# A change to a kernel

A Trainium2 kernel in raw Bass. Each change is traced through the code before it is run; then its result is given, and at the end why.

## The inputs

The reference program's inputs, by name, type and shape:

~~~text
x: float32 [32, 32, 512]
ctx_768: float32 [32, 257, 384]
mask_BxS_bk0: bool [32, 32]
L0_xattn_Wq: float32 [512, 512]
L0_xattn_Wkv: float32 [1024, 384]
L0_attn_Wq: float32 [512, 1024]
L0_attn_bq: float32 [1024]
L0_attn_Wk: float32 [512, 1024]
L0_attn_bk: float32 [1024]
L0_attn_Wv: float32 [512, 1024]
L0_attn_bv: float32 [1024]
L0_attn_Wb: float32 [512, 16]
L0_attn_bb: float32 [16]
L0_attn_Wfd: float32 [512, 16]
L0_attn_bfd: float32 [16]
L0_attn_fast_decay_bias: float32 [16]
L0_attn_Wsd: float32 [512, 16]
L0_attn_bsd: float32 [16]
L0_attn_slow_decay_bias: float32 [16]
L0_attn_Wfg: float32 [512, 16]
L0_attn_bfg: float32 [16]
L0_attn_Wsg: float32 [512, 16]
L0_attn_bsg: float32 [16]
L0_attn_Wg: float32 [512, 1024]
L0_attn_bg: float32 [1024]
L0_attn_onorm_w: float32 [64]
L0_attn_Wo: float32 [1024, 512]
L0_attn_bo: float32 [512]
L0_attn_resonance_flux: float32 []
L0_ffn_router_w: float32 [512, 8]
L0_ffn_gate_proj: float32 [8, 512, 1408]
L0_ffn_up_proj: float32 [8, 512, 1408]
L0_ffn_down_proj: float32 [8, 1408, 512]
~~~

## The kernel

This version passes the check below. Parts that the changes do not touch are left out, as marked.

~~~python
from contextlib import ExitStack
# ... lines 2 to 7 stand in the diff
AX = mybir.AxisListType
P = 128
B, N, C = 32, 32, 512
TOK = B * N
NT = TOK // P
BT = P // N
KC = C // P
M, CY = 257, 384
KY = CY // P
HX, DX = 16, 32
HG = P // DX
H, DK = 16, 64
HC = H * DK // P
HALF = TOK // 2
TH = HALF // P
BH = B // 2
SG = BH * H // P
BS = P // H
E, F = 8, 1408
FC = F // P
NG = 5
EPS = 1e-5
class Chain:
    def __init__(self, eng, sem):
        self.eng, self.sem, self.n, self.base = eng, sem, 0, 0
    def link(self, ins):
        self.n += 1
        ins.then_inc(self.sem, 1)
        self.eng.wait_ge(self.sem, self.base + self.n)
def layer_norm(nc, tag, x_nat, xnT, ident, psum, row_scale=None, residual_T=None, before=None, after=None):
    with ExitStack() as ctx:
        sb = lambda name, shape: ctx.enter_context(nc.sbuf_tensor(tag + name, shape, F32))
        sem = lambda name: ctx.enter_context(nc.semaphore(tag + name))
        stats, mv = sb("stats", [P, NT, 6]), sb("mv", [P, NT, 2])
        var, std, rs = sb("var", [P, NT]), sb("std", [P, NT]), sb("rs", [P, NT])
        xn = sb("xn", [P, NT, C])
        own, added, res_ready, var_ready, std_ready = sem("own"), sem("added"), sem("res"), sem("varr"), sem("stdr")
        xn_ready, tr_done, copied = sem("xnr"), sem("tr"), sem("cp")
        b = before or {}
        with nc.Block() as block:
            @block.sync
            def _(sp):
                if "sync" in b:
                    b["sync"](sp)
            @block.gpsimd
            def _(pool):
                if "gpsimd" in b:
                    b["gpsimd"](pool)
            @block.vector
            def _(dve):
                ch = Chain(dve, own)
                if "vector" in b:
                    b["vector"](dve, ch)
                for t in range(NT):
                    if residual_T is not None:
                        dve.wait_ge(res_ready, t + 1)
                        nc.vector.tensor_tensor(x_nat[:, t, :], x_nat[:, t, :], psum[2 + t % 2], ALU.add).then_inc(added, 1)
                        dve.wait_ge(added, t + 1)
                    ins = nc.vector.bn_stats(stats[:, t, :], x_nat[:, t, :])
                ch.link(ins)
                for t in range(NT):
                    ins = nc.vector.bn_aggr(mv[:, t, :], stats[:, t, :])
                ch.link(ins)
                nc.vector.tensor_scalar(var[:, :], mv[:, :, 1], EPS, None, ALU.add).then_inc(var_ready, 1)
                dve.wait_ge(std_ready, 1)
                ch.link(nc.vector.reciprocal(rs[:, :], std[:, :]))
                if row_scale is not None:
                    ch.link(nc.vector.tensor_tensor(rs[:, :], rs[:, :], row_scale, ALU.mult))
                for t in range(NT):
                    nc.vector.tensor_scalar(xn[:, t, :], x_nat[:, t, :], mv[:, t, 0:1], rs[:, t:t + 1],
                                            ALU.subtract, ALU.mult).then_inc(xn_ready, 1)
            @block.scalar
            def _(act):
                act.wait_ge(var_ready, 1)
                nc.scalar.activation(std[:, :], var[:, :], ACT.Sqrt).then_inc(std_ready, 1)
                for t in range(NT):
                    act.wait_ge(tr_done, t + 1)
                    nc.scalar.copy(xnT[:, :, t * P:(t + 1) * P],
                                   psum[t % 2].rearrange("p (k n) -> p k n", k=KC)).then_inc(copied, 1)
            @block.tensor
            def _(pe):
                if "tensor" in b:
                    b["tensor"](pe)
                if residual_T is not None:
                    for t in range(NT):
                        if t >= 2:
                            pe.wait_ge(added, t - 1)
                        for k in range(KC):
                            mm = pe.transpose(psum[2 + t % 2][:, k * P:(k + 1) * P],
                                              residual_T[:, k, t * P:(t + 1) * P], ident[:, :])
                        mm.then_inc(res_ready, 1)
                for t in range(NT):
# ... lines 100 to 102 left out
                    for k in range(KC):
                        mm = pe.transpose(psum[t % 2][:, k * P:(k + 1) * P], xn[:, t, k * P:(k + 1) * P], ident[:, :])
                    mm.then_inc(tr_done, 1)
                if after is not None:
                    pe.wait_ge(copied, NT)
                    after(pe)
def cross_attention(nc, d, ps, ident, x_nat, xnT, mask_scale):
    with ExitStack() as ctx:
        sb = lambda name, shape: ctx.enter_context(nc.sbuf_tensor(name, shape, F32))
        sem = lambda name: ctx.enter_context(nc.semaphore(name))
        wq = sb("xa_wq", [P, KC, C])
        wkv = sb("xa_wkv", [P, KY, 2 * C])
        ctx_last = sb("ctx_last", [P, KY, B])
        v_last = sb("v_last", [B, C])
        block_mask = sb("block_mask", [P, HG, N])
        qT = sb("qT", [P, KC, TOK])
        oT = sb("oT", [P, KC, TOK])
        mask_u8 = ctx.enter_context(nc.sbuf_tensor("mask_u8", [P, NT], U8))
        x_in, w_in, consts, vl_done, vl_copied, vl_out = (sem("x_in"), sem("xw_in"), sem("consts"), sem("vl_done"),
                                                          sem("vl_copied"), sem("vl_out"))
        def load(sp):
            sp.dma_start(x_nat[:, :, :], d["x"].rearrange("(t p) c -> p t c", p=P)).then_inc(x_in, 16)
            sp.dma_start(mask_u8[:, :], d["mask"]).then_inc(x_in, 16)
            sp.dma_start(wkv[:, :, :], d["wkvT"].rearrange("(k p) n -> p k n", p=P)).then_inc(w_in, 16)
            sp.dma_start(ctx_last[:, :, :], d["ctx_last"].rearrange("(k p) n -> p k n", p=P)).then_inc(w_in, 16)
            sp.dma_start(wq[:, :, :], d["wqT"].rearrange("(k p) n -> p k n", p=P)).then_inc(w_in, 16)
            sp.wait_ge(w_in, 48)
            sp.wait_ge(vl_copied, 1)
            sp.dma_start(d["v_last"], v_last[:, :]).then_inc(vl_out, 16)
        def constants(pool):
# ... lines 133 to 135 left out
            nc.gpsimd.affine_select(out=ident[:, :], in_=ident[:, :], compare_op=ALU.not_equal, fill=1.0, base=0,
# ... lines 137 to 147 left out
        def last_values(pe):
            pe.wait_ge(w_in, 48)
            pe.wait_ge(consts, 2)
            for k in range(KY):
                mm = pe.matmul(ps[7][0:B, :], ctx_last[:, k, :], wkv[:, k, C:2 * C], start=(k == 0), stop=(k == KY - 1))
            mm.then_inc(vl_done, 1)
        layer_norm(nc, "n1_", x_nat, xnT, ident, ps, row_scale=mask_scale[:, :],
                   before={"sync": load, "gpsimd": constants, "vector": mask_rows, "tensor": last_values})
        q_done, q_copied = sem("q_done"), sem("q_copied")
        with nc.Block() as block:
            @block.tensor
            def _(pe):
                for i in range(2 * KC):
# ... lines 161 to 163 left out
                    for k in range(KC):
                        mm = pe.matmul(ps[i % 4], wq[:, k, c * P:(c + 1) * P], xnT[:, k, hf * HALF:(hf + 1) * HALF],
                                       start=(k == 0), stop=(k == KC - 1))
                    mm.then_inc(q_done, 1)
            @block.vector
            def _(dve):
                for i in range(2 * KC):
                    c, hf = i % KC, i // KC
                    dve.wait_ge(q_done, i + 1)
                    nc.vector.tensor_copy(qT[:, c, hf * HALF:(hf + 1) * HALF], ps[i % 4]).then_inc(q_copied, 1)
        attend(nc, d, ps, ident, wkv, block_mask, qT, oT, vl_out)
        layer_norm(nc, "n2_", x_nat, xnT, ident, ps, residual_T=oT)
def attend(nc, d, ps, ident, wkv, block_mask, qT, oT, vl_out):
    with ExitStack() as ctx:
        sb = lambda name, shape: ctx.enter_context(nc.sbuf_tensor(name, shape, F32))
        sem = lambda name: ctx.enter_context(nc.semaphore(name))
        ctxT = [sb(f"ctxT{s}", [P, KY, M]) for s in range(2)]
        kT = [sb(f"xkT{s}", [P, KC, M]) for s in range(2)]
        val = [sb(f"xv{s}", [P, 2, C]) for s in range(2)]
        v_tail = [sb(f"v_tail{s}", [1, C]) for s in range(2)]
        q_blocks = [sb(f"q_blocks{s}", [P, KC, HG, N]) for s in range(2)]
        prob = [sb(f"prob{s}", [P, KC, M]) for s in range(2)]
        probT = [sb(f"probT{s}", [P, 2, C]) for s in range(2)]
        probT_tail = [sb(f"probT_tail{s}", [1, C]) for s in range(2)]
# ... lines 188 to 190 left out
        ctx_in = [sem(f"ctx_in{s}") for s in range(2)]
        k_done, k_copied, v_done, v_copied = sem("k_done"), sem("k_copied"), sem("v_done"), sem("v_copied")
        s_done, max_done, exp_done, norm_done = sem("s_done"), sem("max_done"), sem("exp_done"), sem("norm_done")
        t_done, t_copied, o_done, o_taken, qb_done = sem("t_done"), sem("t_copied"), sem("o_done"), sem("o_taken"), sem("qb_done")
        recip_done, masked_done = sem("recip_done"), sem("masked_done")
        def batches(eng, step):
            step(0, 0, 0)
            with eng.Fori(0, B // 2 - 1) as i:
# ... lines 199 to 201 left out
        first = lambda b: isinstance(b, int) and b == 0
        with nc.Block() as block:
# ... lines 204 to 217 left out
            def _(pe):
                def keys_values(b, s, r):
                    pe.wait_ge(ctx_in[s], (r + 1) * 32)
                    for c in range(KC):
                        if not first(b):
                            pe.wait_ge(exp_done, (b - 1) * KC + c + 1)
                        for k in range(KY):
                            mm = pe.matmul(ps[c][:, 0:M], wkv[:, k, c * P:(c + 1) * P], ctxT[s][:, k, :],
                                           start=(k == 0), stop=(k == KY - 1))
                        mm.then_inc(k_done, 1)
                    if not (isinstance(b, int) and b < 2):
                        pe.wait_ge(t_copied, (b - 1) * 3)
                    for m in range(2):
                        for k in range(KY):
                            mm = pe.matmul(ps[4 + m], ctxT[s][:, k, m * P:(m + 1) * P], wkv[:, k, C:2 * C],
                                           start=(k == 0), stop=(k == KY - 1))
                        mm.then_inc(v_done, 1)
# ... lines 235 to 240 left out
                def apply(b, s, values_ahead):
                    pe.wait_ge(norm_done, b + 1)
                    for m in range(3):
# ... lines 244 to 246 left out
                        bank = [6, 4, 5][m]
                        for c in range(KC):
                            mm = pe.transpose(ps[bank][0:rows, c * P:(c + 1) * P], prob[s][:, c, m * P:m * P + rows],
                                              ident[:, :])
                        mm.then_inc(t_done, 1)
# ... lines 252 to 254 left out
                    for c in range(KC):
                        cols = slice(c * P, (c + 1) * P)
                        for m in range(2):
                            pe.matmul(ps[7][:, cols], val[s][:, m, cols], probT[s][:, m, cols], start=(m == 0), stop=False)
                        mm = pe.matmul(ps[7][:, cols], v_tail[s][:, cols], probT_tail[s][:, cols], start=False, stop=True)
                    mm.then_inc(o_done, 1)
# ... lines 261 to 265 left out
                with pe.Fori(0, B // 2 - 1) as i:
# ... lines 267 to 274 left out
            def _(act):
                def step(b, s, r):
                    for c in range(KC):
                        act.wait_ge(k_done, b * KC + c + 1)
                        nc.scalar.copy(kT[s][:, c, :], ps[c][:, 0:M]).then_inc(k_copied, 1)
                    if not (isinstance(b, int) and b < 2):
                        act.wait_ge(o_done, b - 1)
                    for m in range(2):
                        act.wait_ge(v_done, b * 2 + m + 1)
                        nc.scalar.copy(val[s][:, m, :], ps[4 + m]).then_inc(v_copied, 1)
# ... lines 285 to 290 left out
            def _(dve):
                def spread_queries(b, s):
                    if not (isinstance(b, int) and b < 2):
# ... lines 294 to 325 left out
                with dve.Fori(0, B // 2 - 1) as i:
# ... lines 327 to 333 left out
def project(nc, d, ps, ident, xnT, v_nat):
    with ExitStack() as ctx:
        sb = lambda name, shape: ctx.enter_context(nc.sbuf_tensor(name, shape, F32))
        sem = lambda name: ctx.enter_context(nc.semaphore(name))
# ... lines 338 to 342 left out
        kqT = sb("kqT", [P, HC, 2, HALF])
        vT = sb("vT", [P, HC, HALF])
        q_sq = [sb(f"q_sq{s}", [P, HALF]) for s in range(2)]
        gates = sb("gates", [NG * H, TOK])
        qq = sb("qq", [H, TOK])
        gram = [sb(f"gram{s}", [P, HC, 2, 3, N]) for s in range(2)]
        w_in = [sem(f"pw_in{n}") for n in "kqvg"]
        zeroed, consts, bias_done = sem("g_zeroed"), sem("p_consts"), sem("g_bias_done")
        pj_done, pj_used, sq_done, qq_mm, qq_used = sem("pj_done"), sem("pj_used"), sem("sq_done"), sem("qq_mm"), sem("qq_used")
        pair_done, pair_dve, pair_act = sem("pair_done"), sem("pair_dve"), sem("pair_act")
        gram_out = [sem(f"gram_out{s}") for s in range(2)]
        gates_out = sem("gates_out")
        JOBS = 3 * HC + 1
        PAIRS = 7
        PJ_BANK = [0, 1, 7]
        with nc.Block() as block:
            @block.sync
            def _(sp):
                sp.dma_start(w[0][:, :, :], d["Wk"].rearrange("(k p) n -> p k n", p=P)).then_inc(w_in[0], 16)
                for n, name in enumerate(("bk", "bq", "bv")):
                    sp.dma_start(bias[:, n, :], d[name]).then_inc(w_in[0], 16)
                sp.dma_start(w[1][:, :, :], d["Wq"].rearrange("(k p) n -> p k n", p=P)).then_inc(w_in[1], 16)
                for g, name in enumerate(("b", "fd", "sd", "fg", "sg")):
                    sp.dma_start(w_gates[:, :, g * H:(g + 1) * H],
                                 d["W" + name].rearrange("(k p) h -> p k h", p=P)).then_inc(w_in[3], 16)
                    sp.dma_start(g_bias[g * H:(g + 1) * H, :], d["b" + name]).then_inc(w_in[3], 16)
                sp.wait_ge(zeroed, 1)
                sp.dma_start(g_bias2[H:2 * H, :], d["fast_decay_bias"]).then_inc(w_in[3], 16)
                sp.dma_start(g_bias2[2 * H:3 * H, :], d["slow_decay_bias"]).then_inc(w_in[3], 16)
                sp.dma_start(w[2][:, :, :], d["Wv"].rearrange("(k p) n -> p k n", p=P)).then_inc(w_in[2], 16)
                for t in range(NT):
# ... lines 374 to 382 left out
                for s in range(2):
                    sp.wait_ge(gram_out[s], 16 * NT // 2)
# ... lines 385 to 392 left out
            def tile_cols(t):
                return slice((t % TH) * P, (t % TH + 1) * P)
            @block.tensor
            def _(pe):
                for hf in range(2):
                    cols = slice(hf * HALF, (hf + 1) * HALF)
                    n = hf * JOBS
                    for part in (0, 1, 3, 2):
                        if hf == 0:
                            pe.wait_ge(w_in[part], [64, 16, 16, 16 * (2 * NG + 2)][part])
                        for c in range(HC if part < 3 else 1):
                            if n >= 3:
                                pe.wait_ge(pj_used, n - 2)
                            for k in range(KC):
                                if part < 3:
                                    mm = pe.matmul(ps[PJ_BANK[n % 3]], w[part][:, k, c * P:(c + 1) * P], xnT[:, k, cols],
                                                   start=(k == 0), stop=(k == KC - 1))
                                else:
                                    mm = pe.matmul(ps[PJ_BANK[n % 3]][0:NG * H, :], w_gates[:, k, :], xnT[:, k, cols],
                                                   start=(k == 0), stop=(k == KC - 1))
                            mm.then_inc(pj_done, 1)
# ... lines 414 to 422 left out
                    for t in range(hf * TH, (hf + 1) * TH):
                        tc = tile_cols(t)
                        for j in range(PAIRS):
# ... lines 426 to 429 left out
                            bank = [ps[2 + 2 * (m % 2)], ps[3 + 2 * (m % 2)]]
                            if j < 4:
                                for i in range(2):
                                    for a in range(2):
                                        rows = slice(a * DK, (a + 1) * DK)
                                        mm = pe.matmul(bank[a][:, i * 2 * P:(i + 1) * 2 * P], kqT[rows, 2 * j + i, 0, tc],
                                                       kqT[rows, 2 * j + i, :, tc], start=True, stop=True)
                            elif j < 6:
                                for i in range(4):
                                    for a in range(2):
                                        rows, c = slice(a * DK, (a + 1) * DK), (j - 4) * 4 + i
                                        mm = pe.matmul(bank[a][:, i * P:(i + 1) * P], vT[rows, c, tc], vT[rows, c, tc],
                                                       start=True, stop=True)
                            else:
                                for c in range(HC):
                                    mm = pe.transpose(bank[c // 4][:, (c % 4) * P:(c % 4 + 1) * P], vT[:, c, tc], ident[:, :])
                            mm.then_inc(pair_done, 1)
            def take_pair(eng, copy, a, t, j):
                m = t * PAIRS + j
                eng.wait_ge(pair_done, m + 1)
                bank = ps[2 + 2 * (m % 2) + a]
# ... lines 451 to 453 left out
                if j == 6:
                    copy(v_nat[:, t, a * 512:(a + 1) * 512], bank).then_inc(used, 1)
                    return
                for b in range(BT):
                    rows = slice(b * N, (b + 1) * N)
                    if j < 4:
                        dst = gram[t % 2][rows, 2 * j:2 * j + 2, a, 0:2, :]
                        src = bank.rearrange("p (i e b n) -> p i e b n", i=2, e=2, b=BT)[rows, :, :, b, :]
                    else:
                        dst = gram[t % 2][rows, (j - 4) * 4:(j - 3) * 4, a, 2, :]
                        src = bank.rearrange("p (i b n) -> p i b n", i=4, b=BT)[rows, :, b, :]
                    ins = copy(dst, src)
                ins.then_inc(used, 1)
            @block.vector
            def _(dve):
                dve.wait_ge(w_in[3], 16 * (2 * NG + 2))
                nc.vector.tensor_tensor(g_bias[:, :], g_bias[:, :], g_bias2[:, :], ALU.add).then_inc(bias_done, 1)
                for hf in range(2):
# ... lines 472 to 477 left out
                    nc.vector.tensor_copy(qq[:, hf * HALF:(hf + 1) * HALF], ps[6][0:H, :]).then_inc(qq_used, 1)
                    for t in range(hf * TH, (hf + 1) * TH):
# ... lines 480 to 482 left out
            def _(act):
                for hf in range(2):
                    cols = slice(hf * HALF, (hf + 1) * HALF)
                    if hf:
                        act.wait_ge(pair_done, hf * TH * PAIRS)
                    n = hf * JOBS
                    for part in (0, 1, 3, 2):
                        for c in range(HC if part < 3 else 1):
                            act.wait_ge(pj_done, n + 1)
                            if part == 3:
                                act.wait_ge(bias_done, 1)
                                nc.scalar.activation(gates[:, cols], ps[PJ_BANK[n % 3]][0:NG * H, :], ACT.Sigmoid,
                                                     bias=g_bias[:, 0:1]).then_inc(pj_used, 1)
                            else:
                                dst = vT[:, c, :] if part == 2 else kqT[:, c, part, :]
                                nc.scalar.activation(dst, ps[PJ_BANK[n % 3]], ACT.Silu,
                                                     bias=bias[:, part, c:c + 1]).then_inc(pj_used, 1)
                            n += 1
                    for t in range(hf * TH, (hf + 1) * TH):
                        for j in range(PAIRS):
                            take_pair(act, nc.scalar.copy, 1, t, j)
def recurrence(nc, d, hf):
    with ExitStack() as ctx:
        sb = lambda name, shape: ctx.enter_context(nc.sbuf_tensor(f"{name}_{hf}", shape, F32))
        sem = lambda name: ctx.enter_context(nc.semaphore(f"{name}_{hf}"))
# ... lines 508 to 532 left out
        loaded, own, pool_own, sq_ready, sq_done, nm_ready, root_ready = (
            sem("r_loaded"), sem("r_own"), sem("r_pool"), sem("r_sqr"), sem("r_sqd"), sem("r_nmr"), sem("r_rootr"))
        psi_ready, out_done, stored, zeroed, coef_ready = sem("r_psir"), sem("r_outd"), sem("r_stored"), sem("r_zeroed"), sem("r_coefr")
        LOADS = 2 * SG * BS + 1
        POOL_STEPS = 4
        def bc(ap, shape):
            return ap.to_broadcast([P] + shape)
        with nc.Block() as block:
            @block.sync
            def _(sp):
                sp.dma_start(rf[:, :], d["rf"].to_broadcast([P, 1])).then_inc(loaded, 16)
                for s in range(SG):
                    for i in range(BS):
                        b = (hf * SG + s) * BS + i
                        rows = slice(i * H, (i + 1) * H)
# ... lines 548 to 553 left out
                for s in range(SG):
                    seq = slice((hf * SG + s) * P, (hf * SG + s + 1) * P)
                    sp.dma_start(d["coef"][seq, :], coef[:, s, :, :].rearrange("p j m -> p (j m)")).then_inc(stored, 16)
                    sp.dma_start(d["outw"][seq, :], outw[:, s, :, :].rearrange("p m t -> p (m t)")).then_inc(stored, 16)
                sp.wait_ge(stored, 32 * SG)
# ... lines 559 to 590 left out
            def _(dve):
# ... lines 592 to 626 left out
                tt(cf[:, :, :, 0], beta, kap[:, :, :], ALU.subtract)
                tt(cf[:, :, :, 1], beta, kap[:, :, :], ALU.subtract)
# ... lines 629 to 684 left out
def outputs(nc, d, ps, x_nat, xnT, v_nat):
    with ExitStack() as ctx:
        sb = lambda name, shape: ctx.enter_context(nc.sbuf_tensor(name, shape, F32))
        sem = lambda name: ctx.enter_context(nc.semaphore(name))
        wg, wo = sb("wg", [P, KC, H * DK]), sb("wo", [P, HC, C])
        bg, w_norm, bo, eps = sb("bg", [P, HC]), sb("w_norm", [P, 1]), sb("bo", [P, C]), sb("o_eps", [P, 1])
        same_head = sb("same_head", [P, P])
        gT = sb("gT", [P, HC, TOK])
# ... lines 693 to 696 left out
        w_in, t_in = sem("ow_in"), [sem(f"ot_in{s}") for s in range(2)]
        consts, g_done, g_used = sem("o_consts"), sem("g_done"), sem("g_used")
        u_done, u_copied, o_done, o_squared, o_gated = sem("u_done"), sem("u_copied"), sem("oo_done"), sem("o_squared"), sem("o_gated")
        ss_done, rms_done, inv_done, normed, y_done, y_used = (sem("ss_done"), sem("rms_done"), sem("oinv_done"), sem("normed"),
                                                               sem("y_done"), sem("y_used"))
        x_bias = sem("x_bias")
        with nc.Block() as block:
            @block.sync
            def _(sp):
                sp.dma_start(wg[:, :, :], d["Wg"].rearrange("(k p) n -> p k n", p=P)).then_inc(w_in, 16)
                sp.dma_start(bg[:, :], d["bg"]).then_inc(w_in, 16)
                sp.dma_start(wo[:, :, :], d["Wo"].rearrange("(c p) n -> p c n", p=P)).then_inc(w_in, 16)
                for a in range(2):
                    sp.dma_start(w_norm[a * DK:(a + 1) * DK, :], d["onorm_w"]).then_inc(w_in, 16)
                sp.dma_start(bo[:, :], d["bo"].to_broadcast([P, C])).then_inc(w_in, 16)
                for t in range(NT):
# ... lines 713 to 731 left out
            def _(pe):
                pe.wait_ge(w_in, 96)
                for n in range(2 * HC):
# ... lines 735 to 737 left out
                    for k in range(KC):
                        mm = pe.matmul(ps[n % 4], wg[:, k, c * P:(c + 1) * P], xnT[:, k, hf * HALF:(hf + 1) * HALF],
                                       start=(k == 0), stop=(k == KC - 1))
                    mm.then_inc(g_done, 1)
                pe.wait_ge(g_used, 2 * HC)
                pe.wait_ge(consts, 4)
                for t in range(NT):
                    s = t % 2
                    pe.wait_ge(t_in[s], 16 * 3 * BT * (t // 2 + 1))
                    if t:
                        pe.wait_ge(y_used, t)
                    for h in range(H):
                        for i in range(BT):
                            rows = slice(i * N, (i + 1) * N)
                            a, c = h % 2, h // 2
                            mm = pe.matmul(ps[i][a * DK:(a + 1) * DK, c * DK:(c + 1) * DK], coef[s][rows, h, :],
                                           v_nat[rows, t, h * DK:(h + 1) * DK], start=True, stop=True)
                    mm.then_inc(u_done, 1)
# ... lines 756 to 759 left out
                    for i in range(BT):
                        for c in range(HC):
                            for a in range(2):
                                rows = slice(a * DK, (a + 1) * DK)
                                col = (c % 4) * P + i * N
                                mm = pe.matmul(ps[4 + 2 * a + c // 4][rows, col:col + N], u[rows, i, c * DK:(c + 1) * DK],
                                               outw[s][rows, i, c, :], start=True, stop=True)
                    mm.then_inc(o_done, 1)
# ... lines 768 to 772 left out
                    for c in range(HC):
                        mm = pe.matmul(ps[2], o_g[:, c, :], wo[:, c, :], start=(c == 0), stop=(c == HC - 1))
                    mm.then_inc(y_done, 1)
            @block.scalar
            def _(act):
                act.wait_ge(w_in, 96)
                for n in range(2 * HC):
                    c, hf = n % HC, n // HC
                    act.wait_ge(g_done, n + 1)
                    nc.scalar.activation(gT[:, c, hf * HALF:(hf + 1) * HALF], ps[n % 4], ACT.Silu, bias=bg[:, c:c + 1]).then_inc(g_used, 1)
                act.wait_ge(consts, 4)
                for t in range(NT):
                    act.wait_ge(u_done, t + 1)
                    for i in range(BT):
                        nc.scalar.copy(u[:, i, :], ps[i]).then_inc(u_copied, 1)
# ... lines 788 to 790 left out
                    for a in range(2):
                        for i in range(2):
                            rows = slice(a * DK, (a + 1) * DK)
# ... lines 794 to 802 left out
            def _(dve):
                dve.wait_ge(w_in, 96)
                dve.wait_ge(g_used, 2 * HC)
                for t in range(NT):
# ... lines 807 to 810 left out
                    for a in range(2):
                        for i in range(2):
                            rows = slice(a * DK, (a + 1) * DK)
                            dve.wait_ge(o_squared, 4 * t + 2 * a + i + 1)
                            nc.vector.tensor_tensor(o_g[rows, 4 * i:4 * i + 4, :],
                                                    ps[4 + 2 * a + i][rows, :].rearrange("p (c n) -> p c n", c=4),
                                                    gT[rows, 4 * i:4 * i + 4, t * P:(t + 1) * P], ALU.mult).then_inc(o_gated, 1)
                    dve.wait_ge(rms_done, 2 * (t + 1))
                    nc.vector.reciprocal(o_rms[:, :, :], o_rms[:, :, :]).then_inc(inv_done, 1)
                    dve.wait_ge(inv_done, t + 1)
                    dve.wait_ge(o_gated, 4 * (t + 1))
                    nc.vector.scalar_tensor_tensor(o_g[:, :, :], o_rms[:, :, :], w_norm[:, 0:1], o_g[:, :, :],
                                                   ALU.mult, ALU.mult).then_inc(normed, 1)
                    dve.wait_ge(y_done, t + 1)
                    dve.wait_ge(x_bias, t + 1)
                    nc.vector.tensor_tensor(x_nat[:, t, :], x_nat[:, t, :], ps[2], ALU.add).then_inc(y_used, 1)
def delta_rule(nc, d, ps, ident, x_nat, xnT):
    with nc.sbuf_tensor("v_nat", [P, NT, H * DK], F32) as v_nat:
        project(nc, d, ps, ident, xnT, v_nat)
        for hf in range(2):
            recurrence(nc, d, hf)
        outputs(nc, d, ps, x_nat, xnT, v_nat)
    layer_norm(nc, "n3_", x_nat, xnT, ident, ps)
SCRATCH = {"v_last": (B, C), "gram": (TOK, H * 3 * N), "gates": ((NG + 1) * H, TOK),
           "coef": (B * H, N * 2 * N), "outw": (B * H, 2 * N * N)}
def route(nc, d, ps, xnT, weight):
    with ExitStack() as ctx:
        sb = lambda name, shape: ctx.enter_context(nc.sbuf_tensor(name, shape, F32))
        sem = lambda name: ctx.enter_context(nc.semaphore(name))
        router = sb("router", [P, KC, E])
        order = sb("order", [P, E])
        s, best, at_best, first = sb("s", [P, NT, E]), sb("best", [P, NT]), sb("at_best", [P, NT, E]), sb("first", [P, NT])
        top, chosen, left, e = sb("top", [P, NT, E]), sb("chosen", [P, NT, E]), sb("left", [P, NT, E]), sb("expd", [P, NT, E])
        total = sb("r_total", [P, NT])
        w_in, consts, scored, own, shifted, exp_done = sem("rt_in"), sem("rt_consts"), sem("scored"), sem("rt_own"), sem("shifted"), sem("rt_exp")
        wide = lambda ap: ap[:, :, None].to_broadcast([P, NT, E])
        with nc.Block() as block:
            @block.sync
            def _(sp):
                sp.dma_start(router[:, :, :], d["router_w"].rearrange("(k p) e -> p k e", p=P)).then_inc(w_in, 16)
            @block.gpsimd
            def _(pool):
                for x in range(E):
                    nc.gpsimd.memset(order[:, x:x + 1], float(E - x)).then_inc(consts, 1)
            @block.tensor
            def _(pe):
                pe.wait_ge(w_in, 16)
                for t in range(NT):
                    for k in range(KC):
                        mm = pe.matmul(ps[0][:, t * E:(t + 1) * E], xnT[:, k, t * P:(t + 1) * P], router[:, k, :],
                                       start=(k == 0), stop=(k == KC - 1))
                mm.then_inc(scored, 1)
            @block.scalar
            def _(act):
                act.wait_ge(shifted, 1)
                nc.scalar.activation(e[:, :, :], e[:, :, :], ACT.Exp).then_inc(exp_done, 1)
            @block.vector
            def _(dve):
                link = Chain(dve, own).link
                tt, red = nc.vector.tensor_tensor, nc.vector.tensor_reduce
                dve.wait_ge(scored, 1)
                dve.wait_ge(consts, E)
                link(nc.vector.tensor_copy(s[:, :, :], ps[0][:, 0:NT * E].rearrange("p (t e) -> p t e", e=E)))
                link(nc.vector.tensor_copy(left[:, :, :], s[:, :, :]))
                for rank in range(2):
                    link(red(best[:, :], left[:, :, :], AX.X, ALU.max))
                    if rank == 0:
                        tt(e[:, :, :], s[:, :, :], wide(best), ALU.subtract).then_inc(shifted, 1)
                    link(tt(at_best[:, :, :], left[:, :, :], wide(best), ALU.is_equal))
                    link(tt(at_best[:, :, :], at_best[:, :, :], order[:, None, :].to_broadcast([P, NT, E]), ALU.mult))
                    link(red(first[:, :], at_best[:, :, :], AX.X, ALU.max))
                    link(tt(top[:, :, :], at_best[:, :, :], wide(first), ALU.is_equal))
                    if rank == 0:
                        link(nc.vector.tensor_copy(chosen[:, :, :], top[:, :, :]))
                        link(nc.vector.scalar_tensor_tensor(left[:, :, :], top[:, :, :], -3e38, left[:, :, :], ALU.mult, ALU.add))
                    else:
                        link(tt(chosen[:, :, :], chosen[:, :, :], top[:, :, :], ALU.add))
                dve.wait_ge(exp_done, 1)
                link(tt(e[:, :, :], e[:, :, :], chosen[:, :, :], ALU.mult))
                link(red(total[:, :], e[:, :, :], AX.X, ALU.add))
                link(nc.vector.reciprocal(total[:, :], total[:, :]))
# ... lines 892 to 988 stand in the diff
        ps = [ctx.enter_context(nc.psum_tensor(f"bank{i}", [P, 512], F32))[:, :] for i in range(8)]
        ident = sb("ident", [P, P])
        x_nat = sb("x_nat", [P, NT, C])
        xnT = sb("xnT", [P, KC, TOK])
        mask_scale = sb("mask_scale", [P, NT])
        cross_attention(nc, d, ps, ident, x_nat, xnT, mask_scale)
        delta_rule(nc, d, ps, ident, x_nat, xnT)
        experts(nc, d, ps, ident, x_nat, xnT, out)
def kernel(**inputs):
    import numpy as np
    import concourse.bacc as bacc
    from concourse.bass_utils import run_bass_kernel_spmd as run
    a = {k: np.asarray(v) for k, v in inputs.items()}
    lay = np.ascontiguousarray
    arrays = {
        "x": lay(a["x"].reshape(TOK, C)),
        "mask": lay(a["mask_BxS_bk0"].reshape(NT, P).T),
        "ctxT": lay(a["ctx_768"].transpose(0, 2, 1)),
        "ctx_last": lay(a["ctx_768"][:, M - 1, :].T),
        "wqT": lay(a["L0_xattn_Wq"].T),
        "wkvT": lay(a["L0_xattn_Wkv"].T),
    }
    for name in ("Wq", "Wk", "Wv", "Wg", "Wo", "Wb", "Wfd", "Wsd", "Wfg", "Wsg"):
        arrays[name] = lay(a["L0_attn_" + name])
    for name in ("bq", "bk", "bv", "bg"):
        arrays[name] = lay(a["L0_attn_" + name].reshape(HC, P).T)
    for name in ("bb", "bfd", "bsd", "bfg", "bsg", "fast_decay_bias", "slow_decay_bias", "onorm_w"):
        arrays[name] = lay(a["L0_attn_" + name].reshape(-1, 1))
    arrays["bo"] = lay(a["L0_attn_bo"].reshape(1, C))
    arrays["rf"] = lay(a["L0_attn_resonance_flux"].reshape(1, 1))
    for name in ("router_w", "gate_proj", "up_proj", "down_proj"):
        arrays[name] = lay(a["L0_ffn_" + name])
    nc = bacc.Bacc("TRN2", target_bir_lowering=False, num_devices=1)
    d = {k: nc.dram_tensor("in_" + k, v.shape, mybir.dt.from_np(v.dtype), kind="ExternalInput").ap()
         for k, v in arrays.items()}
    for name, shape in SCRATCH.items():
        d[name] = nc.dram_tensor("scratch_" + name, shape, F32, kind="Internal").ap()
    out = nc.dram_tensor("out", (B, N, C), F32, kind="ExternalOutput").ap()
    perceiver_layer(nc, d, out)
    r = run(nc, [{"in_" + k: v for k, v in arrays.items()}], core_ids=[0])
    return r.results[0]["out"]
~~~

## The check

Each version is built for the chip and then run in the instruction-level simulator with its race detector on. The run must end, and the outputs must be finite and agree with the reference within bounds. A version can fail by a data race, a semaphore race, a deadlock, NaN or inf, wrong values, a read of memory that it has not written, or a refusal by the build. The simulator fills memory that was never written with NaN and refuses most reads of bytes that still belong to an earlier tile.

## Change 1, to the kernel above

~~~diff
--- before.py
+++ after.py
@@ -2,6 +2,7 @@
 import concourse.bass as bass
 from concourse import mybir
 F32 = mybir.dt.float32
+F32R = mybir.dt.float32r
 U8 = mybir.dt.uint8
 ALU = mybir.AluOpType
 ACT = mybir.ActivationFunctionType
@@ -892,97 +893,147 @@
                 link(tt(weight[:, :, :], e[:, :, :], wide(total), ALU.mult))
 def experts(nc, d, ps, ident, x_nat, xnT, out):
     with ExitStack() as ctx:
-        sb = lambda name, shape: ctx.enter_context(nc.sbuf_tensor(name, shape, F32))
+        sb = lambda name, shape, dt=F32: ctx.enter_context(nc.sbuf_tensor(name, shape, dt))
         sem = lambda name: ctx.enter_context(nc.semaphore(name))
         weight = sb("weight", [P, NT, E])
         route(nc, d, ps, xnT, weight)
-        w_gate = [sb(f"w_gate{s}", [P, KC, F]) for s in range(2)]
-        w_up = [sb(f"w_up{s}", [P, KC, F]) for s in range(2)]
-        w_down = [sb(f"w_down{s}", [P, FC, C]) for s in range(2)]
+        x_hi, x_lo = sb("x_hi", [P, KC, TOK], F32R), sb("x_lo", [P, KC, TOK], F32R)
+        raw = [sb(f"w_raw{s}", [P, 3, 512]) for s in range(2)]
+        w_hi = [sb(f"w_hi{s}", [P, 3, 512], F32R) for s in range(2)]
+        w_lo = [sb(f"w_lo{s}", [P, 3, 512], F32R) for s in range(2)]
         silu = [sb(f"silu{s}", [P, HALF]) for s in range(2)]
         hid = [sb(f"hid{s}", [P, HALF]) for s in range(2)]
-        w_in = [sem(f"ew_in{s}") for s in range(2)]
-        gate_done, up_done, silu_done, hid_done, down_done, y_used, stored = (
-            sem("gate_done"), sem("up_done"), sem("silu_done"), sem("hid_done"), sem("down_done"), sem("ey_used"), sem("stored"))
+        h_hi = [sb(f"h_hi{s}", [P, HALF], F32R) for s in range(2)]
+        h_lo = [sb(f"h_lo{s}", [P, HALF], F32R) for s in range(2)]
+        raw_in = [sem(f"raw_in{s}") for s in range(2)]
+        xh_done, xl_done, wh_done, wl_done = sem("xh_done"), sem("xl_done"), sem("wh_done"), sem("wl_done")
+        gate_done, up_done, silu_done, hid_done, hh_done, hl_done, down_done, y_used, stored = (
+            sem("gate_done"), sem("up_done"), sem("silu_done"), sem("hid_done"), sem("hh_done"), sem("hl_done"),
+            sem("down_done"), sem("ey_used"), sem("stored"))
         STEPS = 2 * FC
         with nc.Block() as block:
             @block.sync
             def _(sp):
-                for e in range(E):
-                    s = e % 2
-                    if e >= 2:
-                        sp.wait_ge(down_done, (e - 1) * STEPS * TH)
-                    sp.dma_start(w_gate[s][:, :, :], d["gate_proj"][e].rearrange("(k p) f -> p k f", p=P)).then_inc(w_in[s], 16)
-                    sp.dma_start(w_up[s][:, :, :], d["up_proj"][e].rearrange("(k p) f -> p k f", p=P)).then_inc(w_in[s], 16)
-                    sp.dma_start(w_down[s][:, :, :], d["down_proj"][e].rearrange("(f p) c -> p f c", p=P)).then_inc(w_in[s], 16)
-                sp.wait_ge(y_used, E * NT + 4)
+                for g in range(E * STEPS):
+                    e, f, s = g // STEPS, g % FC, g % 2
+                    if g >= 2:
+                        sp.wait_ge(wl_done, g - 1)
+                        sp.wait_ge(wh_done, g - 1)
+                    cols = slice(f * P, (f + 1) * P)
+                    for n, src in enumerate(("gate_proj", "up_proj")):
+                        sp.dma_start(raw[s][:, n, :].rearrange("p (k f) -> p k f", k=KC),
+                                     d[src][e][:, cols].rearrange("(k p) f -> p k f", p=P)).then_inc(raw_in[s], 16)
+                    sp.dma_start(raw[s][:, 2, :], d["down_proj"][e][cols, :]).then_inc(raw_in[s], 16)
+                sp.wait_ge(y_used, E * NT + TH)
                 sp.dma_start(out.rearrange("b n c -> (b n) c").rearrange("(t p) c -> p t c", p=P), x_nat[:, :, :]).then_inc(stored, 16)
                 sp.wait_ge(stored, 16)
             @block.tensor
             def _(pe):
-                def gate_up(s, base, n):
-                    hf, f = n // FC, n % FC
-                    u = n % 2
+                def gate_up(base, n):
+                    hf, u = n // FC, n % 2
                     pe.wait_ge(silu_done, base + n + 1)
                     pe.wait_ge(hid_done, base + n + 1)
-                    for bank, w, done in ((ps[u], w_gate[s], gate_done), (ps[2 + u], w_up[s], up_done)):
+                    pe.wait_ge(wh_done, base + n + 1)
+                    pe.wait_ge(wl_done, base + n + 1)
+                    for w, bank, done in ((0, ps[u], gate_done), (1, ps[2 + u], up_done)):
                         for k in range(KC):
-                            mm = pe.matmul(bank, w[:, k, f * P:(f + 1) * P], xnT[:, k, hf * HALF:(hf + 1) * HALF],
-                                           start=(k == 0), stop=(k == KC - 1))
+                            hi, lo = w_hi[u][:, w, k * P:(k + 1) * P], w_lo[u][:, w, k * P:(k + 1) * P]
+                            xh, xl = (x[:, k, hf * HALF:(hf + 1) * HALF] for x in (x_hi, x_lo))
+                            pe.matmul(bank, hi, xh, start=(k == 0), stop=False)
+                            pe.matmul(bank, hi, xl, start=False, stop=False)
+                            mm = pe.matmul(bank, lo, xh, start=False, stop=(k == KC - 1))
                         mm.then_inc(done, 1)
-                def down(s, base, e, n):
-                    hf, f = n // FC, n % FC
-                    pe.wait_ge(hid_done, base + n + 3)
+                def down(base, e, n):
+                    hf, f, u = n // FC, n % FC, n % 2
+                    pe.wait_ge(hh_done, base + n + 1)
+                    pe.wait_ge(hl_done, base + n + 1)
                     for j in range(TH):
                         if f == 0:
                             pe.wait_ge(y_used, e * NT + hf * TH + j + 1)
-                        pe.matmul(ps[4 + j], hid[n % 2][:, j * P:(j + 1) * P], w_down[s][:, f, :],
-                                  start=(f == 0), stop=(f == FC - 1)).then_inc(down_done, 1)
-                with pe.Fori(0, E // 2) as i:
-                    for s in range(2):
-                        base = i * 2 * STEPS + s * STEPS
-                        pe.wait_ge(w_in[s], i * 48 + 48)
-                        gate_up(s, base, 0)
-                        for n in range(STEPS):
-                            if n + 1 < STEPS:
-                                gate_up(s, base, n + 1)
-                            down(s, base, i * 2 + s, n)
+                        cols = slice(j * P, (j + 1) * P)
+                        pe.matmul(ps[4 + j], h_hi[u][:, cols], w_hi[u][:, 2, :], start=(f == 0), stop=False)
+                        pe.matmul(ps[4 + j], h_hi[u][:, cols], w_lo[u][:, 2, :], start=False, stop=False)
+                        pe.matmul(ps[4 + j], h_lo[u][:, cols], w_hi[u][:, 2, :], start=False,
+                                  stop=(f == FC - 1)).then_inc(down_done, 1)
+                pe.wait_ge(xh_done, KC)
+                pe.wait_ge(xl_done, KC)
+                with pe.Fori(0, E) as e:
+                    base = e * STEPS
+                    gate_up(base, 0)
+                    for n in range(STEPS):
+                        if n + 1 < STEPS:
+                            gate_up(base, n + 1)
+                        down(base, e, n)
             @block.scalar
             def _(act):
+                def split_weights(g, u, r):
+                    act.wait_ge(raw_in[u], (r + 1) * 48)
+                    if not (isinstance(g, int) and g < 2):
+                        act.wait_ge(down_done, (g - 1) * TH)
+                    nc.scalar.copy(w_hi[u][:, :, :], raw[u][:, :, :]).then_inc(wh_done, 1)
+                def hidden(g, u, ahead, r):
+                    act.wait_ge(gate_done, g + 1)
+                    if not (isinstance(g, int) and g < 2):
+                        act.wait_ge(hid_done, g + 1)
+                    nc.scalar.activation(silu[u][:, :], ps[u], ACT.Silu).then_inc(silu_done, 1)
+                    act.wait_ge(hid_done, g + 3)
+                    nc.scalar.copy(h_hi[u][:, :], hid[u][:, :]).then_inc(hh_done, 1)
+                    if ahead:
+                        split_weights(g + 2, u, r + 1)
                 act.sem_inc(silu_done, 2)
-                with act.Fori(0, E * STEPS // 2) as i:
+                for k in range(KC):
+                    nc.scalar.copy(x_hi[:, k, :], xnT[:, k, :]).then_inc(xh_done, 1)
+                split_weights(0, 0, 0)
+                split_weights(1, 1, 0)
+                hidden(0, 0, True, 0)
+                hidden(1, 1, True, 0)
+                with act.Fori(1, E * STEPS // 2 - 1) as i:
                     for u in range(2):
-                        act.wait_ge(gate_done, i * 2 + u + 1)
-                        act.wait_ge(hid_done, i * 2 + u + 1)
-                        nc.scalar.activation(silu[u][:, :], ps[u], ACT.Silu).then_inc(silu_done, 1)
+                        hidden(i * 2 + u, u, True, i)
+                for u in range(2):
+                    hidden(E * STEPS - 2 + u, u, False, 0)
             @block.vector
             def _(dve):
-                dve.sem_inc(hid_done, 2)
-                dve.sem_inc(y_used, TH)
-                def hidden(base, n):
+                def split_weights(g, u):
+                    dve.wait_ge(wh_done, g + 1)
+                    if not (isinstance(g, int) and g < 2):
+                        dve.wait_ge(down_done, (g - 1) * TH)
+                    nc.vector.tensor_tensor(w_lo[u][:, :, :], raw[u][:, :, :], w_hi[u][:, :, :].bitcast(F32),
+                                            ALU.subtract).then_inc(wl_done, 1)
+                def hidden(base, n, last):
                     u = n % 2
                     dve.wait_ge(up_done, base + n + 1)
                     dve.wait_ge(silu_done, base + n + 3)
                     if not (isinstance(base, int) and base + n < 2):
                         dve.wait_ge(down_done, (base + n - 1) * TH)
                     nc.vector.tensor_tensor(hid[u][:, :], silu[u][:, :], ps[2 + u], ALU.mult).then_inc(hid_done, 1)
+                    dve.wait_ge(hh_done, base + n + 1)
+                    nc.vector.tensor_tensor(h_lo[u][:, :], hid[u][:, :], h_hi[u][:, :].bitcast(F32), ALU.subtract).then_inc(hl_done, 1)
+                    if not (last and n >= STEPS - 2):
+                        split_weights(base + n + 2, u)
                 def add(base, e, hf):
                     for j in range(TH):
                         t = hf * TH + j
                         dve.wait_ge(down_done, (base + (hf + 1) * FC - 1) * TH + j + 1)
                         nc.vector.scalar_tensor_tensor(x_nat[:, t, :], ps[4 + j], weight[:, t, bass.ds(e, 1)], x_nat[:, t, :],
                                                        ALU.mult, ALU.add).then_inc(y_used, 1)
-                def expert(base, e):
+                def expert(base, e, last):
                     for n in range(STEPS):
-                        hidden(base, n)
+                        hidden(base, n, last)
                         if n == FC:
                             add(base, e, 0)
                     add(base, e, 1)
-                expert(0, 0)
-                expert(STEPS, 1)
-                with dve.Fori(1, E // 2) as i:
-                    for s in range(2):
-                        expert(i * 2 * STEPS + s * STEPS, i * 2 + s)
+                dve.sem_inc(hid_done, 2)
+                dve.sem_inc(y_used, TH)
+                for k in range(KC):
+                    dve.wait_ge(xh_done, k + 1)
+                    nc.vector.tensor_tensor(x_lo[:, k, :], xnT[:, k, :], x_hi[:, k, :].bitcast(F32), ALU.subtract).then_inc(xl_done, 1)
+                split_weights(0, 0)
+                split_weights(1, 1)
+                expert(0, 0, False)
+                with dve.Fori(1, E - 1) as e:
+                    expert(e * STEPS, e, False)
+                expert((E - 1) * STEPS, E - 1, True)
 def perceiver_layer(nc, d, out):
     with ExitStack() as ctx:
         sb = lambda name, shape: ctx.enter_context(nc.sbuf_tensor(name, shape, F32))
~~~

### Trace

1. Hunks in order.
 - `F32R` is added.
 - `sb` takes a dtype. The resident `w_gate`, `w_up` and `w_down` buffers go. In come `x_hi`/`x_lo`, two-slot `raw`, `w_hi`, `w_lo`, `h_hi`, `h_lo`, and semaphores `raw_in`, `xh_done`, `xl_done`, `wh_done`, `wl_done`, `hh_done`, `hl_done`.
 - Sync queue: one load group per step g (0 to 175), slot g % 2, three DMAs of 16 each.
 - `gate_up`: three matmuls per k into `ps[u]` and `ps[2 + u]`. `down`: three per j into `ps[4 + j]`.
 - Tensor loop: one expert per trip.
 - Scalar: `split_weights`, `hidden` with a copy into `h_hi`, peeled first and last steps.
 - Vector: `split_weights` into `w_lo`, `hidden` with `h_lo` and a split two steps ahead, then `add`.

2. Constants: HALF = 512, TH = 4, NT = 8, FC = 11, STEPS = 22, E = 8. There are 176 steps in all.

3. Space and legality. Per partition: x_hi and x_lo 32 KiB; raw, w_hi, w_lo 12 KiB each; silu, hid, h_hi, h_lo 4 KiB each. That is 84 KiB, beside x_nat and xnT at 16 KiB each, well under the limit and less than the removed weights took. Each accumulation is at most 512 fp32 columns, one bank. Both operands of every new matmul are F32R, and the `F32R` tiles are written by ScalarE and VectorE in SBUF. The Trainium skill says a float32r destination in a DMA casts, but the DMAs here land in `raw`, which is F32. Nothing printed shows a refusal. Whether `.bitcast(F32)` has some further restriction cannot be read from the lines.

4. Loads. Does group g overwrite `raw` too early? `sp.wait_ge(wl_done, g - 1)` and the same on `wh_done`: for g = 2 both need 1, so the splits of group 0 on both engines have finished reading slot 0. For g = 175 they need 174, which covers group 173. Are two groups ever in flight on one `raw_in[s]`? Group 2 is issued only after split 0, which itself waited for 48. `split_weights(2, 0, 1)` then waits for 96. The Fori trip i = 1 calls the split with r + 1 = 2, a wait of 144 for group 4, the third in slot 0. The counts agree.

5. Scalar trip range. `act.Fori(1, E * STEPS // 2 - 1)` is 1 to 86, so g runs 2 to 173, and its splits reach 175. The two peeled final steps are 174 and 175 with `ahead` False. On VectorE, `last and n >= STEPS - 2` skips exactly the same two splits. The counts match.

6. Bank reuse. `gate_up` at n needs `silu_done >= n + 1`; with the initial 2 that is silu of n - 2, the last reader of `ps[u]`. `hid_done >= n + 1` likewise covers `ps[2 + u]`. The initial increments make n = 0 and 1 pass at once.

7. Hidden buffers. `hid[u]` at g is written after `down_done >= (g - 1) * TH`, which means down(g - 2) is complete. That down had waited on `hh_done` and `hl_done` for g - 2, so both readers of the old `hid[u]` are done. `h_hi[u]` is written after `hid_done >= g + 3`, which inherits the same order. The same-engine read of `hid` for `h_lo` comes after `dve.wait_ge(hh_done, base + n + 1)`, and ScalarE raised that only after seeing `hid_done`; so the write has landed. No race here.

8. Weight slots. `w_hi[u]` and `w_lo[u]` for group g are overwritten after `down_done >= (g - 1) * TH`, i.e. after down(g - 2). `down_done` rides the last of the three matmuls, and the Trainium skill's TensorE page states that MATMULs start and complete in program order, so gate_up(g - 2) and down(g - 2) are finished. No race either. What remains is whether this wait can always be met, since it now sits in VectorE's own queue.

9. First trips for progress. TensorE order is gate_up(0), gate_up(1), down(0), gate_up(2), down(1), and so on. VectorE after `hid(0)` waits `hh_done >= 1`, writes `h_lo`, then split_weights(2, 0) waits `wh_done >= 3` and `down_done >= 4`. Down(0) needs `hh_done >= 1`, `hl_done >= 1` and `y_used >= 1..4`; `y_used` starts at 4. It runs, ScalarE splits group 2, VectorE follows, gate_up(2) proceeds. Steps 1 to 10 repeat this; all have f nonzero in `down` and need no `y_used`.

10. Does the same hold where the half changes, n = 11? VectorE runs `hidden(0, 11, False)` and only after it reaches `if n == FC: add(base, e, 0)`. Inside `hidden`, the last lines are `if not (last and n >= STEPS - 2): split_weights(base + n + 2, u)`, so split_weights(13, 1) is called. It waits `wh_done >= 14` and then `down_done >= (13 - 1) * TH` = 48, which means downs 0 to 11 all complete.

11. Down(11): hf = 11 // 11 = 1 and f = 0, so for j = 0 it waits `y_used >= e * NT + hf * TH + j + 1` = 0 + 4 + 0 + 1 = 5. `y_used` stands at 4 from `dve.sem_inc(y_used, TH)`. The only other increments are in `add`, and the first `add(0, 0, 0)` follows `hidden(0, 11, False)` in VectorE's queue. So VectorE waits for down(11), and down(11) waits for VectorE.

12. Can another engine break the cycle? ScalarE after its copy of `h_hi` for g = 11 calls split_weights(13), which also waits `down_done >= 48`. It therefore never gives `wh_done` 14, so VectorE is held even at its first wait. TensorE is in order and stands at j = 0 of down(11); at that point `down_done` is 44 from downs 0 to 10. The sync queue increments none of these. Nobody can raise `y_used` to 5.

13. Is the add order perhaps harmless elsewhere? At an expert's start, down(22) needs `y_used >= 9`, and `add(0, 0, 1)` comes before hidden(22) on VectorE, so that boundary closes. Only the mid-expert boundary has the add behind the split. It is met in the first expert on every schedule.

14. Weighing. Steps 4 to 8 show no race, and the space and range checks close. The cycle of steps 10 to 12 follows from fixed queue order and fixed counts, with every line printed. The remaining uncertainty is a build refusal over the F32R views, for which no evidence stands. The forecast is a deadlock in the first expert at step 11, with VectorE, ScalarE and TensorE all waiting.

Verdict before the run: it deadlocks (chance of passing: 2 in 100).

### Result

The version deadlocked.

~~~text
DeadlockException: Deadlock detected!
simulate(): machine quiescent with 12 timeline(s) still parked — deadlock:
  Core 0: DVE waits for ACT, ACT waits for PE, PE waits for DVE.
  The program has branches, so an instruction said to be still to come may never run.
  Core 0: DVE is stuck at I-10139 (EventSemaphore, just before kernel.py:1001): wh_done (Sem219) is 13 and must be >= 14. ACT I-9992 (TensorCopy, kernel.py:973) adds 1 on each pass of its loop, and ACT is stuck in that loop at I-10006; 1 more instruction would add to it.
  Core 0: ACT is stuck at I-10006 (TensorCopy, kernel.py:973): down_done (Sem227) is 44 and must be >= 48. PE I-9016 (Matmult, kernel.py:956) adds 1 on each pass of its loop, and PE is stuck in that loop at I-9510; 87 more instructions would add to it.
  Core 0: PE is stuck at I-9510 (Matmult, kernel.py:954): ey_used (Sem228) is 4 and must be >= 5. DVE I-10142 (TensorScalarPtr, kernel.py:1018) would add 1, but comes 2 instructions after I-10139, where DVE is stuck; 23 more instructions would add to it.
  Core 0: SP is stuck at I-8129 (EventSemaphore, just before kernel.py:924): wl_done (Sem220) is 1
~~~

## Trying a fix

Steps 10 to 12 found it: `wh_done` 13 of 14 holds VectorE, `down_done` 44 of 48 ScalarE, `ey_used` 4 of 5 TensorE. The repair must put `add(base, e, 0)` ahead of `split_weights(13, 1)`. SP's line is cut off after `wl_done`.

~~~diff
--- before.py
+++ after.py
@@ -1001,5 +1001,5 @@
                     nc.vector.tensor_tensor(w_lo[u][:, :, :], raw[u][:, :, :], w_hi[u][:, :, :].bitcast(F32),
                                             ALU.subtract).then_inc(wl_done, 1)
-                def hidden(base, n, last):
+                def hidden(base, n):
                     u = n % 2
                     dve.wait_ge(up_done, base + n + 1)
@@ -1010,6 +1010,4 @@
                     dve.wait_ge(hh_done, base + n + 1)
                     nc.vector.tensor_tensor(h_lo[u][:, :], hid[u][:, :], h_hi[u][:, :].bitcast(F32), ALU.subtract).then_inc(hl_done, 1)
-                    if not (last and n >= STEPS - 2):
-                        split_weights(base + n + 2, u)
                 def add(base, e, hf):
                     for j in range(TH):
@@ -1020,7 +1018,9 @@
                 def expert(base, e, last):
                     for n in range(STEPS):
-                        hidden(base, n, last)
+                        hidden(base, n)
                         if n == FC:
                             add(base, e, 0)
+                        if not (last and n >= STEPS - 2):
+                            split_weights(base + n + 2, n % 2)
                     add(base, e, 1)
                 dve.sem_inc(hid_done, 2)
~~~

At n = 11 `add` needs only down(10), which needs nothing later from VectorE. It raises `y_used` to 8, so down(11) brings `down_done` to 48 and both splits of group 13 proceed. At n = 21 the split needs down(21), which has f = 10 and no `y_used` wait. Slots and counts stay the same. What remains is a race or wrong F32R values in the steps not yet reached; neither looks likely. Chance of passing: 90 in 100.

The patched version passed the check.

The run confirms that `add(base, e, 0)` ahead of the split ends the ring, and that no race or wrong value was hidden behind it; the patched version was not run on a chip. The patch cures the fault and keeps the whole change. It gives up no overlap: the split of group 13 waits for all of down(11), which needs all four adds, so it could never have come before them. By the code, calling that `add` just before `hidden` of step 11 would also serve.

## Why change 1 failed

The rule comes from the code and is confirmed by the message: each queue runs in order, so a wait must not precede, in its own queue, the increment that leads to it.

The `y_used` wait was in the kernel before the change too. There `add` followed a `hidden` without a split, whose `down_done` wait at n = 11 was only 40.

A chip would hang as well, since the same waits stand in the same in-order queues; not run there.

The trace in hindsight. One sentence is false: step 13 says that only the mid-expert boundary has the add behind the split. At n = 21 `hidden` also ends in a split, of group 23, ahead of `add(base, e, 1)`. That split is harmless for another reason: it needs `down_done` 88, downs 0 to 21, and none of those needs that add. Steps 10 to 12 decided the case, and they hold.

Step 3 left the F32R views open. The version reached the simulator, so the build did not refuse them, and the patched version keeps the same `.bitcast(F32)` operands. The races closed in steps 4 to 8 stand by the code, and the patched version passed with the sync, scalar and tensor code they rest on unchanged.

To carry over. When a wait is put into an in-order queue, check at every step where the pattern of waits changes, not only in the first trips, whether it depends, directly or through other queues, on an increment issued later in that same queue.
